# A change to a kernel

A Trainium2 kernel in raw Bass. Each change is traced through the code before it is run; then its result is given, and at the end why.

## The inputs

From the reference program:

~~~python
kernel_name = 'mk_xattn_ffn_d2_seqx_r8_4fec8c'
~~~

The reference program's inputs, by name, type and shape:

~~~text
x: float32 [4, 256, 256]
ctx_2048: float32 [4, 256, 256]
L0_ffn_gate_weight: float32 [64, 256]
L0_ffn_gate_up_proj: float32 [64, 192, 256]
L0_ffn_down_proj: float32 [64, 256, 96]
L1_ffn_w1: float32 [1024, 256]
L1_ffn_b1: float32 [1024]
L1_ffn_ln_g: float32 [1024]
L1_ffn_ln_b: float32 [1024]
L1_ffn_w2: float32 [256, 1024]
L1_ffn_b2: float32 [256]
~~~

## The kernel

This version passes the check below. Parts that the changes do not touch are left out, as marked.

~~~python
from contextlib import ExitStack
import concourse.bass as bass
from concourse import mybir
F32 = mybir.dt.float32
BF16 = mybir.dt.bfloat16
I32 = mybir.dt.int32
U32 = mybir.dt.uint32
ALU = mybir.AluOpType
ACT = mybir.ActivationFunctionType
AX = mybir.AxisListType
P = 128
BATCH, SEQ, D = 4, 256, 256
TOKENS = BATCH * SEQ
TILES = TOKENS // P
TPB = SEQ // P
KB = D // P
EXPERTS, INTER, TOPK = 64, 96, 4
HEADS = 16
HD = D // HEADS
INNER = 1024
IC = INNER // P
# ... lines 22 to 40 left out
FP8_MAX = 448.0
# ... lines 42 to 46 left out
INT_ROUND = 1.5 * 2.0 ** 23
# ... lines 48 to 53 left out
def build(nc, x_in, ctx_in, gate_in, wgu_in, wdn_in, w1_in, b1_in, g_in, lb_in, w2_in, b2_in, out):
    with ExitStack() as stack:
        def sb(name, shape, dt=F32):
            return stack.enter_context(nc.sbuf_tensor(name, shape, dt))
        sems = {}
        def sem(name):
            if name not in sems:
                sems[name] = stack.enter_context(nc.semaphore(name))
            return sems[name]
        xs = nc.dram_tensor("slot_rows", [ALL_SLOTS, D], F32, kind="Internal").ap()
        ys = nc.dram_tensor("expert_rows", [ALL_SLOTS, D], F32, kind="Internal").ap()
        bank = [stack.enter_context(nc.psum_tensor(f"bank{i}", [P, 512], F32)) for i in range(8)]
# ... lines 66 to 79 left out
        xn = take(TPB * D)
        xv = take(TPB * D)
# ... lines 82 to 92 left out
        KT = [take(HEADS * SEQ, BF16) for _ in range(BATCH)]
        take = carve(KEY_FREE * EW)
        w1f = take(KB * INNER)
        w2f = take(IC * D)
        w1m = take(KB * INNER)
        w1q = take(KB * INNER, BF16)
        w2q = take(IC * D, BF16)
        yg = take(TPB * TOPK * D)
        QT = take(TPB * HEADS * P, BF16)
        assert KEY_FREE * EW + 3 * 2048 + 2 * 1024 <= WEIGHT_FREE * EW
        b1b = take(INNER)
        lgb = take(INNER)
        lbb = take(INNER)
# ... lines 106 to 118 left out
        hb = w1f.rearrange("p (j n) -> p j n", j=TPB)
        sqj = w2f[:, 0:INNER]
        h2q = w2f[:, INNER:2 * INNER].bitcast(BF16)
        h2qT = w1m[:, 0:INNER].bitcast(BF16)
# ... lines 123 to 126 left out
        onehot = sb("onehot", [P, TILES, TOPK, EXPERTS], BF16)
        ident_f = sb("ident_f", [P, P])
        ident_b = sb("ident_b", [P, P], BF16)
        before_b = sb("before_b", [P, P], BF16)
        ones_b = sb("ones_b", [P, P], BF16)
# ... lines 132 to 141 left out
        rk = sb("rk", [P, TPB, TOPK, EXPERTS])
# ... lines 143 to 154 left out
        wsafe = sb("wsafe", [P, TILES * KB])
        wrec = sb("wrec", [P, TILES * KB])
        xsafe = sb("xsafe", [P, TPB * KB])
        xrec = sb("xrec", [P, TPB * KB])
        coef = sb("coef", [P, 2, TPB, KB, TPB])
        top8 = sb("top8", [P, TILES, 8])
        idx8 = sb("idx8", [P, TPB, 8], U32)
        idxf = sb("idxf", [P, TPB, TOPK])
        rank = sb("rank", [P, TPB, TOPK])
        spa = sb("spa", [P, TPB, TOPK])
        slot = sb("slot", [P, TILES, TOPK], I32)
        flagf = sb("flagf", [P, 1])
        flag = sb("flag", [P, 1], I32)
        nmax = sb("nmax", [P, TILES])
        zsum = sb("zsum", [P, TILES])
        ej = sb("ej", [P, EXPERTS])
        top4 = sb("top4", [P, TILES, TOPK])
        wsum = sb("wsum", [P, TILES])
        comb = sb("comb", [P, TILES, TOPK])
        snm = sb("snm", [P, TPB * HEADS])
# ... lines 175 to 189 left out
        hsc = sb("hsc", [P, 6, TPB])
        nbias = sb("nbias", [P, 1])
        hsq = sb("hsq", [P, TPB])
        GROUPS = [(0, 0, 1), (0, 1, 2)] + [(b, 0, TPB) for b in range(1, BATCH)]
# ... lines 194 to 197 left out
        def _(sp):
# ... lines 199 to 203 left out
            for i in range(4):
                n = MAIN // 4
                sp.dma_start(xs[i * n:(i + 1) * n, :].rearrange("(p k) d -> p k d", p=P),
                             zero[:].unsqueeze(1).to_broadcast([P, n // P, D])).then_inc(sem("slots_zeroed"), 16)
# ... lines 208 to 213 left out
            for i in range(2):
                sp.wait_ge(sem(f"rows_scattered{i}"), 16 * TILES * TOPK // 2)
# ... lines 216 to 253 left out
            with sp.If(spilled > 0):
# ... lines 255 to 258 left out
                for i in range(2):
                    sp.wait_ge(sem(f"spill_scattered{i}"), 16 * TILES * TOPK // 2)
                with sp.Fori(0, EXPERTS) as e:
# ... lines 262 to 265 left out
                    with sp.Fori(0, SPILL_CHUNKS) as c:
# ... lines 267 to 274 left out
                        sp.sem_inc(sem("spill_turns"), 1)
            sp.wait_ge(sem("y_done"), EXPERTS)
            sp.wait_ge(sem("flag_seen"), 1)
            for dst, src, n in ((b1b, b1_in, INNER), (lgb, g_in, INNER), (lbb, lb_in, INNER), (b2b, b2_in, D)):
                sp.dma_start(dst, src.rearrange("(o n) -> o n", o=1).to_broadcast([P, n])) \
# ... lines 280 to 286 left out
        def _(pool):
# ... lines 288 to 293 left out
            pool.memset(before_b[:], 1.0).then_inc(made, 1)
# ... lines 295 to 301 left out
            pool.affine_select(out=before_b[:], in_=before_b[:], compare_op=ALU.is_gt, fill=0.0, base=0,
# ... lines 303 to 305 left out
            pool.memset(ones_b[:], 1.0).then_inc(consts, 1)
# ... lines 307 to 309 left out
            for i in range(BATCH + 2):
                if i < BATCH:
                    o = i * TPB * D
                    v, m = cv[:, o:o + TPB * D], cm[:, o:o + TPB * D]
                    pool.wait_ge(sem("ctx_steps"), i + 1)
                    pool.tensor_tensor(v, v, m, ALU.add).then_inc(sem("ctx_rounded"), 1)
                    pool.wait_ge(sem("ctx_rounded"), i + 1)
                    pool.tensor_tensor(wq[:, o:o + TPB * D], v, m, ALU.subtract).then_inc(sem("wq_ready"), 1)
                if i < 2:
                    continue
                if i == 2:
                    pool.wait_ge(sem("slots_zeroed"), 16 * 4)
                b = i - 2
                pool.wait_ge(sem("slot_ready"), b + 1)
                for j in range(TPB):
                    t = b * TPB + j
                    for k in range(TOPK):
                        pool.indirect_dma_start(
                            out=xs[0:MAIN, :], out_offset=bass.IndirectOffsetOnAxis(ap=slot[:, t, k:k + 1], axis=0),
                            in_=x1n[:, b % 2, j, :], in_offset=None,
                            bounds_check=MAIN - 1, oob_is_err=False).then_inc(sem(f"rows_scattered{b % 2}"), 16)
            pool.wait_ge(sem("ctx_again"), 16)
            r4 = kr.rearrange("p (r d) -> p r d", d=HD)
            for b in range(BATCH):
# ... lines 334 to 339 left out
                pool.tensor_tensor(r4, k4, Kv[:, :, 0, :], ALU.subtract).then_inc(sem("k_rest"), 1)
# ... lines 341 to 344 left out
                pool.tensor_tensor(r4, r4, Kv[:, :, 1, :], ALU.subtract).then_inc(sem("k_rest"), 1)
# ... lines 346 to 353 left out
            with pool.If(spilled > 0):
                pool.wait_ge(sem("spill_zeroed"), 16 * ((ALL_SLOTS - MAIN) // P))
                for t in range(TILES):
                    pool.wait_ge(sem("spill_normed"), t + 1)
                    for k in range(TOPK):
# ... lines 359 to 364 left out
            def gather(b):
                if b >= 1:
                    pool.wait_ge(sem("combined"), TPB * b)
                for j in range(TPB):
                    at = [bass.IndirectOffsetOnAxis(ap=slot[:, b * TPB + j, k:k + 1], axis=0) for k in range(TOPK)]
                    for k in range(TOPK):
                        n = j * TOPK + k
# ... lines 372 to 374 left out
                    with pool.If(spilled > 0):
                        pool.wait_ge(sem(f"y_gathered{j}"), 16 * TOPK * (b + 1))
                        for k in range(TOPK):
                            n = j * TOPK + k
# ... lines 379 to 381 left out
                        pool.wait_ge(sem("spill_gathered"), 16 * TOPK * (b * TPB + j + 1))
                    pool.sem_inc(sem(f"y_here{j}"), 1)
# ... lines 384 to 391 left out
            def affine(c):
                pool.wait_ge(sem("hn_ready"), c + 1)
                pool.tensor_tensor(hb[:, 1, :], hb[:, 1, :], lgb, ALU.mult).then_inc(sem("gained"), 1)
                pool.wait_ge(sem("gained"), c + 1)
                pool.tensor_tensor(hb[:, 1, :], hb[:, 1, :], lbb, ALU.add).then_inc(sem("affine1_done"), 1)
                xc = x[:, c * TPB:(c + 1) * TPB, :]
                pool.tensor_tensor(xc, xc, b2b.unsqueeze(1).to_broadcast([P, TPB, D]), ALU.add) \
# ... lines 399 to 405 left out
            for i in range(BATCH + 1):
                if i + 1 < BATCH:
# ... lines 408 to 410 left out
                if i + 1 < BATCH:
                    values(i + 1)
        @block.tensor
        def _(pe):
# ... lines 415 to 417 left out
            pe.wait_ge(sem("cmaxb_ready"), 1)
            pe.matmul(bank[0][:, P:P + TILES * KB], cmaxb[:], ident_f[0:TILES * KB, 0:TILES * KB],
                      start=True, stop=True).then_inc(sem("cmax_spread"), 1)
            wv = wq.rearrange("p (t k d) -> p t k d", t=TILES, k=KB)
            xv4 = xq.rearrange("p (t k d) -> p t k d", t=TPB, k=KB)
            def ranks(b):
                pe.wait_ge(sem("onehot_ready"), b + 1)
                if b >= 1:
                    pe.wait_ge(sem("rank_read"), b)
                for j in range(TPB):
                    t = b * TPB + j
                    for tt in range(t + 1):
                        for k in range(TOPK):
                            ins = pe.matmul(bank[7][:, j * EXPERTS:(j + 1) * EXPERTS],
                                            before_b[:] if tt == t else ones_b[:], onehot[:, tt, k, :],
                                            start=(tt == 0 and k == 0), stop=(tt == t and k == TOPK - 1))
                ins.then_inc(sem("rank_ready"), 1)
            def products(b):
                pe.wait_ge(sem("wq_ready"), b + 1)
                if b >= 1:
                    pe.wait_ge(sem("wqT_copied"), b)
                for k in range(KB):
                    for j in range(TPB):
                        n = k * TPB + j
                        ins = pe.transpose(bf(bank[1][:, 0:256])[:, n * P:(n + 1) * P],
# ... lines 443 to 462 left out
            def router(b):
                pe.wait_ge(sem("x1n_ready"), TPB * (b + 1))
                if b >= 1:
                    pe.wait_ge(sem("x1nT_copied"), b)
                for j in range(TPB):
                    for k in range(KB):
                        n = j * KB + k
                        ins = pe.transpose(bank[5][:, n * P:(n + 1) * P], x1n[:, b % 2, j, k * P:(k + 1) * P],
                                           ident_f[:])
                ins.then_inc(sem("x1nT_ready"), 1)
                pe.wait_ge(sem("x1nT_copied"), b + 1)
                if b == 0:
                    pe.wait_ge(sem("gate_loaded"), 16)
                if b >= 1:
                    pe.wait_ge(sem("logits_copied"), b)
                for j in range(TPB):
                    for k in range(KB):
                        n = j * KB + k
                        ins = pe.matmul(bank[6][:, j * EXPERTS:(j + 1) * EXPERTS], x1nT[:, n * P:(n + 1) * P],
# ... lines 482 to 493 stand in the diff
                                    start=(tt == 0 and k == 0), stop=(tt == TILES - 1 and k == TOPK - 1))
            ins.then_inc(sem("counts_ready"), 1)
            pe.wait_ge(sem("counts_read"), 1)
            def turn_rows(e, u, again):
                pe.wait_ge(sem(f"rows_loaded{u % XBUF}"), (e // XBUF + 1) * 16 if isinstance(e, int) else
                           (e + (XBUF - u % XBUF)) * (16 // XBUF))
                if again:
                    pe.wait_ge(sem("xT_copied"), e - 1)
                for k in range(KB):
                    ins = pe.transpose(bank[u % 2][:, k * SLOTS:(k + 1) * SLOTS],
# ... lines 504 to 562 left out
            with pe.If(spilled > 0):
                n = SPILL_CHUNK
                with pe.Fori(0, EXPERTS) as e:
                    pe.wait_ge(sem("spill_weights"), e * 32 + 32)
                    pe.sem_inc(sem("spill_experts"), 1)
# ... lines 568 to 587 left out
            pe.sem_inc(sem("flag_seen"), 1)
            Qv = Q6.rearrange("p (t h r) -> p t h r", t=TPB, h=HEADS)
            U = len(UNITS)
            def turn_queries(b, g):
# ... lines 592 to 595 left out
                if g >= 2:
                    pe.wait_ge(sem(f"qT_copied{g % 2}"), 2 * b + 1)
# ... lines 598 to 601 left out
            def scores(b, u):
                qt, heads = UNITS[u]
                nk = (qt + 1) * P
                if u in (0, 4):
                    for i in range(2):
                        pe.wait_ge(sem(f"qT_copied{i}"), 2 * b + qt + 1)
# ... lines 608 to 641 left out
            def turn_back(b, qt):
                pe.wait_ge(sem("oT_copied"), TPB * b + qt + 1)
                if qt == 1 and b < BATCH - 1:
# ... lines 645 to 653 left out
                    pe.wait_ge(sem("h2qT_copied"), TPB * c)
                for n in range(TPB * KB):
                    ins = pe.transpose(bf(bank[7][:, 0:256])[:, n * P:(n + 1) * P], x3q[:, n * P:(n + 1) * P],
                                       ident_b[:])
                ins.then_inc(sem("x3qT_ready"), 1)
            def up(c, j):
                t = c * TPB + j
# ... lines 661 to 677 stand in the diff
                    pe.wait_ge(sem("h2qT_copied"), t)
                for k in range(IC):
                    ins = pe.transpose(bf(bank[7][:, :])[:, k * P:(k + 1) * P],
# ... lines 681 to 695 stand in the diff
                att, ffn, nxt, end = i < BATCH, 1 <= i <= BATCH, i + 1 < BATCH, i >= 2
                for h in range(2 * (U + 2)):
                    s, early = h // 2, h % 2 == 0
                    if att and h == AT["o0_turn"]:
                        turn_back(i, 0)
                    if i == 0 and h == AT["g_turn"]:
# ... lines 702 to 721 left out
                        up(i - 1, (h - AT["up"]) // 2)
        @block.scalar
        def _(act):
            copy = act.copy
            act.wait_ge(sem("var1_ready"), 1)
            act.activation(rstd[:], rstd[:], ACT.Sqrt).then_inc(sem("std1_ready"), 1)
            act.wait_ge(sem("wrec_ready"), 1)
            cvb = cv.rearrange("p (b d) -> p b d", d=P)
            cxb = ctx_a.rearrange("p (b d) -> p b d", d=P)
            for i in range(BATCH + 1):
                if 1 <= i:
                    act.wait_ge(sem("var2_ready"), i)
                    act.activation(rstd[:, (i - 1) * TPB:i * TPB], rstd[:, (i - 1) * TPB:i * TPB], ACT.Sqrt) \
                        .then_inc(sem("std2_ready"), 1)
                for b in ((0, 1) if i == 0 else (i + 1,)):
                    if b < BATCH:
                        for n in range(b * TPB * KB, (b + 1) * TPB * KB):
                            ins = act.activation(cvb[:, n, :], cxb[:, n, :], ACT.Copy, scale=wrec[:, n:n + 1])
                        ins.then_inc(sem("ctx_scaled"), 1)
                if i < BATCH:
                    act.wait_ge(sem("wqT_ready"), i + 1)
                    if i >= 1:
                        act.wait_ge(sem("fp8_product"), TPB * i)
                    act.copy(wqT, bf(bank[1][:, 0:256])).then_inc(sem("wqT_copied"), 1)
                    act.wait_ge(sem("xqT_ready"), i + 1)
                    act.copy(xqT, bf(bank[2][:, 0:256])).then_inc(sem("xqT_copied"), 1)
                if 1 <= i:
                    act.wait_ge(sem("x1nT_ready"), i)
# ... lines 750 to 753 left out
            for t in range(TILES):
                if t >= 1:
                    act.wait_ge(sem("z_ready"), t)
                act.activation(ej[:], logits[:, t, :], ACT.Exp, bias=nmax[:, t:t + 1], scale=1.0,
# ... lines 758 to 794 left out
            def root(out, var, scale, bias):
                act.activation(out, var, ACT.Ln, scale=scale, bias=bias).then_inc(sem("act_chain"), 1)
                rooted[0] += 1
                act.wait_ge(sem("act_chain"), rooted[0])
                return act.activation(out, out, ACT.Exp, scale=-0.5)
            def exps(b, u):
# ... lines 801 to 805 left out
                for i, h in enumerate(heads):
                    c = qt * HEADS + h
                    ins = act.activation(Pb[u % 2][:, i * nk:(i + 1) * nk], bank[u % 2][:, i * nk:(i + 1) * nk],
                                         ACT.Exp, bias=snm[:, c:c + 1], scale=1.0,
# ... lines 810 to 815 left out
            def query_parts(g, n):
# ... lines 817 to 824 left out
                src = (x2v if n == 0 else qrv)[:, rows, :].unsqueeze(2) \
                    .to_broadcast([P, (hi - lo) * HEADS, last - first, HD])
                act.copy(Qv[:, rows, first:last, :], src).then_inc(sem("q_parts"), 1)
            def copy_queries(b, g):
# ... lines 829 to 832 left out
                act.copy(QT[0:SROWS, o:o + 8 * P], bf(bank[5 + g % 2][0:SROWS, :])) \
                    .then_inc(sem(f"qT_copied{g % 2}"), 1)
# ... lines 835 to 840 left out
            for i in range(BATCH + 2):
                att, ffn, nxt, end = i < BATCH, 1 <= i <= BATCH, i + 1 < BATCH, i >= 2
                c = i - 1
                for h in range(2 * (U + 2)):
# ... lines 845 to 849 left out
                    for n in range(3):
                        if i == 0 and h == AT["g_part0"] + n:
                            query_parts(1, n)
                    if i == 0 and h == AT["g_copy"]:
                        copy_queries(0, 2)
                    if end and h - AT["h_turned"] in (0, 2):
# ... lines 856 to 862 stand in the diff
                        act.wait_ge(sem("x3_var"), c + 1)
                        root(xv2[:, 1, :], xv2[:, 0, :], 1.0, 0.0).then_inc(sem("x3_rooted"), 1)
                    if ffn and h == AT["x3_turned"]:
                        act.wait_ge(sem("x3qT_ready"), c + 1)
                        act.copy(x3qT, bf(bank[7][:, 0:256])).then_inc(sem("x3qT_copied"), 1)
                    if ffn and h == AT["acts"]:
                        act.preload_act_table_set(SILU)
                        for j in range(TPB):
                            act.wait_ge(sem("z_done"), 2 * (c * TPB + j + 1))
                            act.activation(hb[:, j, :], hb[:, j, :], ACT.Silu).then_inc(sem("silu_done"), 1)
                        for j in range(TPB):
                            act.wait_ge(sem("silu_done"), c * TPB + j + 1)
                            act.activation(hb[:, j, :], hb[:, j, :], ACT.Gelu).then_inc(sem("gelu_done"), 1)
# ... lines 876 to 881 left out
                    if ffn and h == AT["h_norm"]:
                        act.wait_ge(sem("h_rstd"), c + 1)
                        act.activation(hb[:, 1, :], hb[:, 1, :], ACT.Identity, scale=hv[:, 1, 1:2],
# ... lines 885 to 889 left out
                    if ffn and h == AT["h_sq"]:
                        for j in range(TPB):
                            act.wait_ge(sem(f"affine{j}_done"), c + 1)
                            act.activation(sqj, hb[:, j, :], ACT.Square, accum_out=hsq[:, j:j + 1]) \
                                .then_inc(sem("h_sq"), 1)
                            act.wait_ge(sem("h_sq"), c * TPB + j + 1)
                        root(hv[:, 4, :], hsq[:], 1.0 / INNER, eps[:, 0:1]).then_inc(sem("h_rms"), 1)
# ... lines 897 to 901 left out
        def _(dve):
            seq = [0]
            def then(ins):
                seq[0] += 1
                ins.then_inc(sem("dve_chain"), 1)
                dve.wait_ge(sem("dve_chain"), seq[0])
            def later(ins):
                seq[0] += 1
                ins.then_inc(sem("dve_chain"), 1)
# ... lines 911 to 917 left out
            dve.tensor_scalar(rstd[:], mv[:, :, 1], LN_EPS, None, ALU.add).then_inc(sem("var1_ready"), 1)
            dve.wait_ge(sem("ctx_loaded"), 16)
            cx = ctx_a.rearrange("p (b d) -> p b d", d=P)
            dve.tensor_reduce(cmax[:], cx, AX.X, ALU.max, apply_absolute_value=True).then_inc(sem("cmax_ready"), 1)
# ... lines 922 to 924 left out
            then(dve.tensor_reduce(cmax1[:], bank[0][0:TILES * KB, 0:P], AX.X, ALU.max))
            dve.tensor_copy(cmaxb[:], cmax1[:].to_broadcast([TILES * KB, P])).then_inc(sem("cmaxb_ready"), 1)
            dve.wait_ge(sem("cmax_spread"), 1)
            then(dve.tensor_scalar(wsafe[:], bank[0][:, P:P + TILES * KB], 1e-6, None, ALU.max))
            then(dve.reciprocal(wrec[:], wsafe[:]))
            dve.tensor_scalar(wrec[:], wrec[:], FP8_MAX, None, ALU.mult).then_inc(sem("wrec_ready"), 1)
            then(dve.tensor_scalar(wsafe[:], wsafe[:], 1.0 / FP8_MAX, None, ALU.mult))
# ... lines 932 to 934 left out
            def ctx_steps(b):
                o = b * TPB * D
                dve.wait_ge(sem("ctx_scaled"), b + 1)
                steps(cv[:, o:o + TPB * D], cm[:, o:o + TPB * D]).then_inc(sem("ctx_steps"), 1)
            xnb = xn.rearrange("p (b d) -> p b d", d=P)
            def quantize(b):
                for j in range(TPB):
                    t = b * TPB + j
                    ins = dve.tensor_scalar(xn[:, j * D:(j + 1) * D], x[:, t, :], mv[:, t, 0:1], rstd[:, t:t + 1],
                                            ALU.subtract, ALU.mult)
                then(ins)
                then(dve.tensor_reduce(xsafe[:], xnb, AX.X, ALU.max, apply_absolute_value=True))
                then(dve.tensor_scalar(xsafe[:], xsafe[:], 1e-4, None, ALU.max))
                then(dve.reciprocal(xrec[:], xsafe[:]))
                then(dve.tensor_scalar(xrec[:], xrec[:], FP8_MAX, None, ALU.mult))
                then(dve.tensor_tensor(xv.rearrange("p (b d) -> p b d", d=P), xnb,
                                       xrec[:].unsqueeze(2).to_broadcast([P, TPB * KB, P]), ALU.mult))
                then(steps(xv, xm))
                then(dve.tensor_tensor(xv, xv, xm, ALU.add))
                if b >= 1:
                    dve.wait_ge(sem("xqT_ready"), b)
                dve.tensor_tensor(xq, xv, xm, ALU.subtract).then_inc(sem("xq_ready"), 1)
                then(dve.tensor_scalar(xsafe[:], xsafe[:], 1.0 / FP8_MAX, None, ALU.mult))
                for j in range(TPB):
                    ins = dve.tensor_tensor(
                        coef[:, b % 2, j, :, :].rearrange("p k n -> p n k"),
                        xsafe[:, j * KB:(j + 1) * KB].unsqueeze(1).to_broadcast([P, TPB, KB]),
                        wsafe[:, b * TPB * KB:(b + 1) * TPB * KB].rearrange("p (n k) -> p n k", k=KB), ALU.mult)
                then(ins)
            def add_products(b):
                lo, hi = b * TPB, (b + 1) * TPB
                dve.wait_ge(sem("fp8_product"), TPB * (b + 1))
                for k in range(KB):
                    for t in range(lo, hi):
                        for n in range(TPB):
                            j = t - lo
                            ins = dve.scalar_tensor_tensor(
                                out=x[:, t, n * P:(n + 1) * P],
                                in0=bank[3 + j][:, k * SEQ + n * P:k * SEQ + (n + 1) * P],
                                scalar=coef[:, b % 2, j, k, n:n + 1], in1=x[:, t, n * P:(n + 1) * P],
                                op0=ALU.mult, op1=ALU.add)
                    if k == 0:
                        then(ins)
                ins.then_inc(sem("x1_ready"), 1)
                dve.wait_ge(sem("x1_ready"), b + 1)
                for t in range(lo, hi):
                    ins = dve.bn_stats(stats[:, t, :], x[:, t, :])
                then(ins)
                for t in range(lo, hi):
                    ins = dve.bn_aggr(mv[:, t, :], stats[:, t, :])
                then(ins)
                dve.tensor_scalar(rstd[:, lo:hi], mv[:, lo:hi, 1], LN_EPS, None, ALU.add) \
                    .then_inc(sem("var2_ready"), 1)
            def norm(b):
                lo, hi = b * TPB, (b + 1) * TPB
                dve.wait_ge(sem("std2_ready"), b + 1)
                then(dve.reciprocal(rstd[:, lo:hi], rstd[:, lo:hi]))
                if b >= 2:
                    dve.wait_ge(sem(f"rows_scattered{b % 2}"), 16 * TPB * TOPK * (b // 2))
                for t in range(lo, hi):
                    dve.tensor_scalar(x1n[:, b % 2, t - lo, :], x[:, t, :], mv[:, t, 0:1], rstd[:, t:t + 1],
                                      ALU.subtract, ALU.mult).then_inc(sem("x1n_ready"), 1)
            def choose(b):
# ... lines 998 to 1009 left out
                then(dve.tensor_copy(idxf[:], idx8[:, :, 0:TOPK]))
                for t in range(lo, hi):
                    ins = dve.tensor_tensor(onehot[:, t, :, :],
                                            iota_e[:].unsqueeze(1).to_broadcast([P, TOPK, EXPERTS]),
                                            idxf[:, t - lo, :].unsqueeze(2).to_broadcast([P, TOPK, EXPERTS]),
                                            ALU.is_equal)
                ins.then_inc(sem("onehot_ready"), 1)
                dve.wait_ge(sem("onehot_ready"), b + 1)
            def place(b):
                lo, hi = b * TPB, (b + 1) * TPB
                dve.wait_ge(sem("rank_ready"), b + 1)
                for t in range(lo, hi):
                    ins = dve.tensor_tensor(rk[:, t - lo, :, :], onehot[:, t, :, :],
                                            bank[7][:, (t - lo) * EXPERTS:(t - lo + 1) * EXPERTS].unsqueeze(1)
                                            .to_broadcast([P, TOPK, EXPERTS]), ALU.mult)
                ins.then_inc(sem("rank_read"), 1)
                then(dve.tensor_scalar(spa[:], idxf[:], float(SPILL - SLOTS), float(MAIN - SLOTS), ALU.mult, ALU.add))
                dve.wait_ge(sem("rank_read"), b + 1)
                then(dve.tensor_reduce(rank[:], rk[:], AX.X, ALU.add))
                then(dve.scalar_tensor_tensor(out=spa[:], in0=rank[:], scalar=float(SLOTS), in1=spa[:],
                                              op0=ALU.is_ge, op1=ALU.mult))
                then(dve.scalar_tensor_tensor(out=rank[:], in0=idxf[:], scalar=float(SLOTS), in1=rank[:],
                                              op0=ALU.mult, op1=ALU.add))
# ... lines 1033 to 1050 stand in the diff
            dve.tensor_copy(flag[:], flagf[:]).then_inc(sem("flag_ready"), 1)
            dve.sem_inc(sem("counts_read"), 1)
            dve.sem_inc(sem("stage_a_done"), 1)
            dve.tensor_tensor(top4[:], top8[:, :, 0:TOPK], top8[:, :, 0:1].to_broadcast([P, TILES, TOPK]),
                              ALU.subtract).then_inc(sem("top4_shifted"), 1)
            dve.wait_ge(sem("top4_shifted"), 1)
            dve.tensor_scalar(nmax[:], top8[:, :, 0], -1.0, None, ALU.mult).then_inc(sem("nmax_ready"), 1)
            dve.wait_ge(sem("z_ready"), TILES + 1)
            then(dve.reciprocal(zsum[:], zsum[:]))
            then(dve.tensor_tensor(top4[:], top4[:], zsum[:].unsqueeze(2).to_broadcast([P, TILES, TOPK]), ALU.mult))
            then(dve.tensor_reduce(wsum[:], top4[:], AX.X, ALU.add))
            then(dve.tensor_scalar(wsum[:], wsum[:], 1e-12, None, ALU.max))
            then(dve.reciprocal(wsum[:], wsum[:]))
            then(dve.tensor_tensor(comb[:], top4[:], wsum[:].unsqueeze(2).to_broadcast([P, TILES, TOPK]), ALU.mult))
# ... lines 1065 to 1099 left out
            def ternary(n):
                if n == 0:
                    dve.wait_ge(sem("ternary_loaded"), 16 * 2)
                    dve.tensor_reduce(wabs[:, 0:1], w1f, AX.X, ALU.add, apply_absolute_value=True) \
                        .then_inc(sem("wabs_ready"), 1)
                if n == 1:
                    dve.tensor_reduce(wabs[:, 1:2], w2f, AX.X, ALU.add, apply_absolute_value=True) \
                        .then_inc(sem("wabs_ready"), 1)
                if n == 3:
                    then(dve.tensor_scalar(winv[:], bank[4 + (WEIGHT_TURN * UNROLL + n) % 2][:, P:P + 2],
                                           1.0 / (INNER * D), 1e-5, ALU.mult, ALU.max))
                    then(dve.reciprocal(wscale[:], winv[:]))
                for k, (w, q, name) in enumerate(((w1f, w1q, "w1q_ready"), (w2f, w2q, "w2q_ready"))):
                    if n == 5 + 3 * k:
                        then(dve.tensor_scalar(w1m, w, wscale[:, k:k + 1], INT_ROUND, ALU.mult, ALU.add))
                    if n == 6 + 3 * k:
                        then(dve.tensor_scalar(w1m, w1m, INT_ROUND, -1.0, ALU.subtract, ALU.max))
# ... lines 1117 to 1129 left out
            with dve.If(spilled > 0):
# ... lines 1131 to 1136 left out
                dve.tensor_scalar(rstd[:], mv[:, :, 1], LN_EPS, None, ALU.add).then_inc(sem("spill_var"), 1)
# ... lines 1138 to 1140 left out
                for t in range(TILES):
                    if t >= 2:
                        dve.wait_ge(sem(f"spill_scattered{t % 2}"), 16 * TOPK * (t // 2))
                    dve.tensor_scalar(x1n[:, t % 2, 0, :], x[:, t, :], mv[:, t, 0:1], rstd[:, t:t + 1],
                                      ALU.subtract, ALU.mult).then_inc(sem("spill_normed"), 1)
# ... lines 1146 to 1157 left out
            def refine(est, var, tmp):
                then(dve.scalar_tensor_tensor(out=tmp, in0=est, scalar=-0.5, in1=est, op0=ALU.mult, op1=ALU.mult))
                then(dve.tensor_tensor(tmp, tmp, var, ALU.mult))
                return dve.scalar_tensor_tensor(out=est, in0=tmp, scalar=1.5, in1=est, op0=ALU.add, op1=ALU.mult)
            def combine(g):
                b, lo, hi = GROUPS[g]
                for j in range(lo, hi):
                    dve.wait_ge(sem(f"y_here{j}"), b + 1)
                    dve.wait_ge(sem(f"y_gathered{j}"), 16 * TOPK * (b + 1))
                for k in range(TOPK):
                    for j in range(lo, hi):
                        t, n = b * TPB + j, j * TOPK + k
                        ins = dve.scalar_tensor_tensor(out=x[:, t, :], in0=yg[:, n * D:(n + 1) * D],
                                                       scalar=comb[:, t, k:k + 1], in1=x[:, t, :],
                                                       op0=ALU.mult, op1=ALU.add)
                        if k == TOPK - 1:
# ... lines 1174 to 1189 left out
            def norm_queries(g):
                b, lo, hi = GROUPS[g]
                later(dve.tensor_scalar(qv[:, 0, lo:hi], qmv[:, lo:hi, 1], LN_EPS, float(HD), ALU.add, ALU.mult))
# ... lines 1193 to 1196 left out
                for j in range(lo, hi):
                    ins = dve.tensor_scalar(x2n[:, j * D:(j + 1) * D], x[:, b * TPB + j, :], qmv[:, j, 0:1],
                                            qv[:, 1, j:j + 1], ALU.subtract, ALU.mult)
                ins.then_inc(sem("q_rest"), 1)
                dve.wait_ge(sem("q_rest"), 3 * g + 1)
            def rest(g, n):
# ... lines 1203 to 1205 left out
                dve.tensor_tensor(qrv[:, rows, :], (x2v if n == 1 else qrv)[:, rows, :],
                                  Qv[:, rows, 0 if n == 1 else 3, :], ALU.subtract).then_inc(sem("q_rest"), 1)
                dve.wait_ge(sem("q_rest"), 3 * g + n + 1)
            def copy_queries(b, g):
                dve.wait_ge(sem("qT_ready"), 4 * b + g + 1)
                o = ((g // 2) * HEADS + (g % 2) * 8) * P
                dve.tensor_copy(QT[0:SROWS, o:o + 8 * P], bf(bank[5 + g % 2][0:SROWS, :])) \
                    .then_inc(sem(f"qT_copied{g % 2}"), 1)
            def largest(b, u):
# ... lines 1215 to 1217 left out
                dve.tensor_reduce(snm[:, c:c + nh], bank[u % 2][:].rearrange("p (h k) -> p h k", h=nh),
                                  AX.X, ALU.max, negate=True).then_inc(sem("snm_ready"), 1)
# ... lines 1220 to 1229 left out
            def add_attention(b, qt):
# ... lines 1231 to 1234 left out
                then(dve.tensor_tensor(on.rearrange("p (h d) -> p h d", d=HD),
                                       bank[7 - qt][:, 0:D].rearrange("p (h d) -> p h d", d=HD),
                                       sinv[:].unsqueeze(2).to_broadcast([P, HEADS, HD]), ALU.mult))
                dve.tensor_tensor(x[:, t, :], x[:, t, :], on, ALU.add).then_inc(sem("x3_ready"), 1)
                dve.wait_ge(sem("x3_ready"), t + 1)
# ... lines 1240 to 1244 left out
            def x3_stats(c):
                stat_rows(c, xmv, None)
                then(dve.tensor_scalar(xv2[:, 0, 0:TPB], xmv[:, :, 1], LN_EPS, None, ALU.add))
                then(dve.reciprocal(xv2[:, 3, 0:TPB], xv2[:, 0, 0:TPB]))
                then(dve.tensor_tensor(xv2[:, 3, 0:TPB], xv2[:, 3, 0:TPB], xmv[:, :, 1], ALU.mult))
                dve.tensor_scalar(xv2[:, 0, TPB:2 * TPB], xv2[:, 3, 0:TPB], LN_EPS, None, ALU.add) \
                    .then_inc(sem("x3_var"), 1)
                dve.wait_ge(sem("x3_var"), c + 1)
            def x3_quant(c):
                dve.wait_ge(sem("x3_rooted"), c + 1)
                then(refine(xv2[:, 1, :], xv2[:, 0, :], xv2[:, 2, :]))
                for j in range(TPB):
                    ins = dve.tensor_scalar(x3n[:, j * D:(j + 1) * D], x[:, c * TPB + j, :], xmv[:, j, 0:1],
                                            xv2[:, 1, j:j + 1], ALU.subtract, ALU.mult)
                then(ins)
                then(dve.tensor_reduce(xsc[:, 0, :], x3n.rearrange("p (j d) -> p j d", j=TPB), AX.X, ALU.max,
                                       apply_absolute_value=True))
                steps_of(xsc, xsc[:, 0, :], xv2[:, 1, TPB:2 * TPB])
                for j in range(TPB):
                    ins = dve.tensor_scalar(x3n[:, j * D:(j + 1) * D], x3n[:, j * D:(j + 1) * D],
                                            xsc[:, 3, j:j + 1], INT_ROUND, ALU.mult, ALU.add)
                then(ins)
                dve.tensor_scalar(x3q, x3n, INT_ROUND, 127.0, ALU.subtract, ALU.min).then_inc(sem("x3q_ready"), 1)
# ... lines 1268 to 1276 stand in the diff
            def inner_stats(c):
                for j in range(TPB):
                    dve.wait_ge(sem("gelu_done"), c * TPB + j + 1)
                    for n in range(2):
                        ins = dve.bn_stats(st2[:, 2 * j + n, :], hb[:, j, n * 512:(n + 1) * 512])
                then(ins)
# ... lines 1283 to 1285 left out
                later(dve.tensor_scalar(hv[:, 0, :], hmv[:, :, 1], LN_EPS, None, ALU.add))
            def inner_rstd(c):
                dve.wait_ge(sem("h_rooted"), c + 1)
                then(refine(hv[:, 1, :], hv[:, 0, :], hv[:, 2, :]))
                dve.scalar_tensor_tensor(out=nbias[:], in0=hmv[:, 1, 0:1], scalar=-1.0, in1=hv[:, 1, 1:2],
                                         op0=ALU.mult, op1=ALU.mult).then_inc(sem("h_rstd"), 1)
                then(dve.scalar_tensor_tensor(out=hb[:, 0, :], in0=hb[:, 0, :], scalar=hmv[:, 0, 0:1], in1=lgb,
                                              op0=ALU.subtract, op1=ALU.mult))
                dve.scalar_tensor_tensor(out=hb[:, 0, :], in0=hb[:, 0, :], scalar=hv[:, 1, 0:1], in1=lbb,
# ... lines 1295 to 1323 stand in the diff
            norm_queries(0)
            rest(0, 1)
            rest(0, 2)
            copy_queries(0, 1)
            dve.wait_ge(sem("ffn_loaded"), 16 * 4)
            for i in range(BATCH + 2):
                att, ffn, nxt, end = i < BATCH, 1 <= i <= BATCH, i + 1 < BATCH, i >= 2
# ... lines 1331 to 1381 left out
def kernel(**inputs):
# ... lines 1383 to 1390 left out
    a["L1_ffn_w1"] = a["L1_ffn_w1"].reshape(INNER, KB, P).transpose(2, 1, 0)
# ... lines 1392 to 1397 left out
    out = nc.dram_tensor("out_0", (BATCH, SEQ, D), F32, kind="ExternalOutput").ap()
# ... lines 1399 to 1401 left out
~~~

## The check

Each version is built for the chip and then run in the instruction-level simulator with its race detector on. The run must end, and the outputs must be finite and agree with the reference within bounds. A version can fail by a data race, a semaphore race, a deadlock, NaN or inf, wrong values, a read of memory that it has not written, or a refusal by the build. The simulator fills memory that was never written with NaN and refuses most reads of bytes that still belong to an earlier tile.

## Change 1, to the kernel above

~~~diff
--- before.py
+++ after.py
@@ -482,12 +482,12 @@
                                         gateT[:, k, :], start=(k == 0), stop=(k == KB - 1))
                 ins.then_inc(sem("logits_ready"), 1)
             for i in range(BATCH + 2):
+                if 1 <= i <= BATCH:
+                    router(i - 1)
                 if i >= 2:
                     ranks(i - 2)
                 if i < BATCH:
                     products(i)
-                if 1 <= i <= BATCH:
-                    router(i - 1)
             for tt in range(TILES):
                 for k in range(TOPK):
                     ins = pe.matmul(bank[1][:, 0:EXPERTS], ones_b[:], onehot[:, tt, k, :],
@@ -661,17 +661,17 @@
                 pe.wait_ge(sem("x3qT_copied"), c + 1)
                 if j == 0 and c >= 1:
                     pe.wait_ge(sem("out_ready"), TPB * c)
-                if j == 1:
-                    pe.wait_ge(sem("z_done"), 2 * t)
                 for n in range(2):
+                    if j == 1:
+                        pe.wait_ge(sem("z_done"), 2 * t - 1 + n)
                     for k in range(KB):
                         ins = pe.matmul(bank[5 + n][:, :], x3qT[:, (j * KB + k) * P:(j * KB + k + 1) * P],
                                         w1q[:, k * INNER + n * 512:k * INNER + (n + 1) * 512],
                                         start=(k == 0), stop=(k == KB - 1))
-                ins.then_inc(sem("up_ready"), 1)
+                    ins.then_inc(sem("up_ready"), 1)
             def turn_inner(c, j):
                 t = c * TPB + j
-                pe.wait_ge(sem("h2q_ready"), c + 1)
+                pe.wait_ge(sem("h2q_ready"), t + 1)
                 if j == 0 and c + 1 < BATCH:
                     pe.wait_ge(sem("x3_ready"), TPB * (c + 1) + 1)
                 if j == 1:
@@ -681,15 +681,17 @@
                                        h2q[:, j * INNER + k * P:j * INNER + (k + 1) * P], ident_b[:])
                 ins.then_inc(sem("h2qT_ready"), 1)
             def down(c):
-                if c + 2 < BATCH:
-                    pe.wait_ge(sem("qT_copied0"), 2 * (c + 3))
                 for j in range(TPB):
+                    if c + 2 < BATCH:
+                        pe.wait_ge(sem(f"qT_copied{j}"), 2 * (c + 3))
+                    if j == 1 and c + 1 < BATCH:
+                        pe.wait_ge(sem("x3_ready"), TPB * (c + 2))
                     pe.wait_ge(sem("h2qT_copied"), c * TPB + j + 1)
                     for k in range(IC):
-                        ins = pe.matmul(bank[5][:, j * D:(j + 1) * D],
+                        ins = pe.matmul(bank[5 + j][:, 0:D],
                                         h2qT[:, (j * IC + k) * P:(j * IC + k + 1) * P],
                                         w2q[:, k * D:(k + 1) * D], start=(k == 0), stop=(k == IC - 1))
-                ins.then_inc(sem("down_ready"), 1)
+                    ins.then_inc(sem("down_ready"), 1)
             turn_queries(0, 0)
             turn_queries(0, 1)
             for i in range(BATCH + 2):
@@ -856,7 +858,7 @@
                         j = (h - AT["h_turned"]) // 2
                         act.wait_ge(sem("h2qT_ready"), (c - 1) * TPB + j + 1)
                         if c >= 2:
-                            act.wait_ge(sem("down_ready"), c - 1)
+                            act.wait_ge(sem("down_ready"), TPB * (c - 1))
                         act.copy(h2qT[:, j * INNER:(j + 1) * INNER], bf(bank[7][:, :])) \
                             .then_inc(sem("h2qT_copied"), 1)
                     if ffn and h == AT["x3_root"]:
@@ -1033,18 +1035,18 @@
                 dve.tensor_tensor(slot[:, lo:hi, :], rank[:], spa[:], ALU.add).then_inc(sem("slot_ready"), 1)
             ctx_steps(0)
             for i in range(BATCH + 2):
+                if 1 <= i <= BATCH:
+                    add_products(i - 1)
+                if 1 <= i <= BATCH:
+                    norm(i - 1)
                 if i >= 2:
                     choose(i - 2)
-                if 1 <= i <= BATCH:
-                    add_products(i - 1)
                 if i < BATCH:
                     quantize(i)
                 if i >= 2:
                     place(i - 2)
                 if i + 1 < BATCH:
                     ctx_steps(i + 1)
-                if 1 <= i <= BATCH:
-                    norm(i - 1)
             dve.wait_ge(sem("counts_ready"), 1)
             then(dve.tensor_reduce(flagf[:], bank[1][:, 0:EXPERTS], AX.X, ALU.max))
             then(dve.tensor_scalar(flagf[:], flagf[:], SLOTS + 0.5, None, ALU.is_ge))
@@ -1268,9 +1270,9 @@
                 later(dve.tensor_scalar(xsc[:, 4, :], xsc[:, 2, :], winv[:, 0:1], None, ALU.mult))
             def inner(c, j):
                 t = c * TPB + j
-                dve.wait_ge(sem("up_ready"), t + 1)
                 dve.wait_ge(sem("dve_chain"), seq[0])
                 for n in range(2):
+                    dve.wait_ge(sem("up_ready"), 2 * t + n + 1)
                     dve.scalar_tensor_tensor(out=hb[:, j, n * 512:(n + 1) * 512], in0=bank[5 + n][:, :],
                                              scalar=xsc[:, 4, j:j + 1], in1=b1b[:, n * 512:(n + 1) * 512],
                                              op0=ALU.mult, op1=ALU.add).then_inc(sem("z_done"), 1)
@@ -1295,29 +1297,31 @@
                                          op0=ALU.mult, op1=ALU.add).then_inc(sem("affine0_done"), 1)
                 dve.wait_ge(sem("affine0_done"), c + 1)
             def inner_largest(c):
+                later(dve.tensor_reduce(hsc[:, 0, 0:1], hb[:, 0, :], AX.X, ALU.max, apply_absolute_value=True))
                 dve.wait_ge(sem("affine1_done"), c + 1)
-                then(dve.tensor_reduce(hsc[:, 0, :], hb, AX.X, ALU.max, apply_absolute_value=True))
+                then(dve.tensor_reduce(hsc[:, 0, 1:2], hb[:, 1, :], AX.X, ALU.max, apply_absolute_value=True))
             def inner_quant(c):
                 dve.wait_ge(sem("h_rms"), c + 1)
                 then(dve.tensor_scalar(hv[:, 3, :], hsq[:], 1.0 / INNER, LN_EPS, ALU.mult, ALU.add))
                 then(refine(hv[:, 4, :], hv[:, 3, :], hv[:, 5, :]))
                 steps_of(hsc, hsc[:, 0, :], hv[:, 4, :])
                 for j in range(TPB):
-                    ins = dve.tensor_scalar(hb[:, j, :], hb[:, j, :], hsc[:, 3, j:j + 1], INT_ROUND,
-                                            ALU.mult, ALU.add)
-                then(ins)
+                    dve.tensor_scalar(hb[:, j, :], hb[:, j, :], hsc[:, 3, j:j + 1], INT_ROUND, ALU.mult, ALU.add) \
+                        .then_inc(sem("h_steps"), 1)
                 if c >= 1:
                     dve.wait_ge(sem("h2qT_ready"), TPB * c)
-                dve.tensor_scalar(h2q, hb.rearrange("p j n -> p (j n)"), INT_ROUND, 127.0, ALU.subtract, ALU.min) \
-                    .then_inc(sem("h2q_ready"), 1)
+                for j in range(TPB):
+                    dve.wait_ge(sem("h_steps"), c * TPB + j + 1)
+                    dve.tensor_scalar(h2q[:, j * INNER:(j + 1) * INNER], hb[:, j, :], INT_ROUND, 127.0,
+                                      ALU.subtract, ALU.min).then_inc(sem("h2q_ready"), 1)
                 later(dve.tensor_scalar(hsc[:, 4, :], hsc[:, 2, :], winv[:, 1:2], None, ALU.mult))
             def finish(c):
                 dve.wait_ge(sem("x3_biased"), c + 1)
-                dve.wait_ge(sem("down_ready"), c + 1)
                 dve.wait_ge(sem("dve_chain"), seq[0])
                 for j in range(TPB):
                     t = c * TPB + j
-                    dve.scalar_tensor_tensor(out=x[:, t, :], in0=bank[5][:, j * D:(j + 1) * D],
+                    dve.wait_ge(sem("down_ready"), t + 1)
+                    dve.scalar_tensor_tensor(out=x[:, t, :], in0=bank[5 + j][:, 0:D],
                                              scalar=hsc[:, 4, j:j + 1], in1=x[:, t, :],
                                              op0=ALU.mult, op1=ALU.add).then_inc(sem("out_ready"), 1)
             combine(0)
~~~

### Trace

1. The diff, in order.
   - Hunk 1: the tensor stage-A loop. `router(i - 1)` moves ahead of `ranks(i - 2)` and `products(i)`. Banks 1, 5, 6, 7; semaphores `x1n_ready`, `x1nT_ready`, `x1nT_copied`, `logits_ready`, `wqT_ready`.
   - Hunk 2: `up` increments `up_ready` once per n and waits `z_done` at `2 * t - 1 + n`; banks 5 and 6. `turn_inner` waits `h2q_ready` at `t + 1`.
   - Hunk 3: `down` writes `bank[5 + j][:, 0:D]` with one `down_ready` per j, and has new waits on `qT_copied{j}` and `x3_ready`.
   - Hunk 4: the scalar wait on `down_ready` becomes `TPB * (c - 1)`.
   - Hunk 5: the vector stage-A loop. `add_products` and `norm` move ahead of `choose`.
   - Hunk 6: `inner` waits `up_ready` per n.
   - Hunk 7: `inner_largest` splits its reduce, `inner_quant` adds `h_steps` and writes `h2q` in halves, and `finish` reads `bank[5 + j]`.

2. Hunk 1, first trips. At i=0 the tensor queue runs `products(0)` only, since `1 <= i` and `i >= 2` are both false. At i=1 it now runs `router(0)` and then `products(1)`. Before the change it ran `products(1)` and then `router(0)`. At i=2 it is `router(1)`, `ranks(0)`, `products(2)`. The last trips are i=4: `router(3)`, `ranks(2)`; and i=5: `ranks(3)`.

3. What `router(0)` needs. It opens with `pe.wait_ge(sem("x1n_ready"), TPB * (b + 1))`, value 2. It then transposes into bank 5 and increments `x1nT_ready` to 1. Next comes `pe.wait_ge(sem("x1nT_copied"), b + 1)`, value 1, in the middle of the function. Everything later on the tensor queue, `products(1)` included, sits behind that wait, because an engine's wait holds its own instruction stream.

4. Can `x1n_ready` reach 2? On the vector queue at i=1, `add_products(0)` waits `fp8_product` >= 2, which `products(0)` of the tensor trip i=0 supplies. It then increments `var2_ready` to 1. Scalar trip i=1 starts with `act.wait_ge(sem("var2_ready"), i)`, value 1, and increments `std2_ready`. `norm(0)` waits `std2_ready` >= 1 and increments `x1n_ready` twice. Its moved position helps here, and `b >= 2` is false. This wait is met, so `router(0)` reaches its transposes.

5. Who meets `x1nT_copied` >= 1? The scalar loop is not in the diff. Its trip i=0 has no `1 <= i` part. In trip i=1 the printed order is:
   - `std2_ready`;
   - the `cvb` scaling for b=2;
   - under `if i < BATCH:`, `act.wait_ge(sem("wqT_ready"), i + 1)`, value 2;
   - the two copies;
   - only afterwards, `if 1 <= i: act.wait_ge(sem("x1nT_ready"), i)`, followed by lines left out.

   The copy out of bank 5 therefore comes after the scalar engine has passed `wqT_ready` >= 2.

6. Who raises `wqT_ready` to 2? It announces the transposes of `wq` into bank 1, which only `products(b)` issues, once per b. The scalar side reads bank 1 by `act.copy(wqT, bf(bank[1][:, 0:256]))` after waiting i+1, so the value is 1 after `products(0)` and 2 after `products(1)`. `products(1)` stands behind `router(0)` on the tensor queue.

   The waits close a ring. The tensor engine holds at `x1nT_copied` >= 1 inside `router(0)`. The scalar engine holds at `wqT_ready` >= 2 before it can copy x1nT.

7. Is there a way out through the unseen lines? The increment of `x1nT_copied` is not printed. Could the vector queue make it instead, in `choose`? `choose(0)` runs at vector i=2, after `add_products(1)`, which waits `fp8_product` >= 4. That count needs `products(1)`, so this route is blocked by the same ring. The scalar copies for i=1 cannot be earlier either, since the wait for `x1nT_ready` is printed after the `i < BATCH` block. Scalar trip i=0 cannot hold it, because there is nothing in bank 5 to read then: `var2_ready` 1, `std2_ready` 1 and hence `x1n_ready` 2 come only with scalar trip i=1. No way out appears.

8. Does the old order avoid it? There `products(1)` came before `router(0)`, so `wqT_ready` reached 2 and `xqT_ready` 2 while the scalar engine was in its `i < BATCH` block. The engine then went on to the x1nT copy. That order matches the scalar queue; the new one crosses it.

9. Hunk 5 on its own. `norm(i - 1)` now precedes `quantize(i)`. For i=1 the vector engine waits for `std2_ready` 1, which the scalar engine gives before any wait on bank 1, so no cycle starts there. `norm(2)` waits `rows_scattered0` >= 128, fed by `slot_ready` 1 from `place(0)` at i=2, while `norm(2)` is at i=3. The pool needs `ctx_steps` >= 3 first, given at i=1. That part closes.

10. Hunks 2 and 6. For t=1, n=0 waits `z_done` >= 1 (bank 5 read for t=0) and n=1 waits 2 (bank 6 read). For t=7 the values are 13 and 14. `up_ready` counts 2t+n+1, with two increments per t, ending at 16. These agree.

11. Hunks 3, 4 and 7. `down_ready` ends at 8, and `finish` waits t+1. The scalar wait at c=2 asks for 2, meaning `down(0)` has both halves. `down(0)` with j=1 uses bank 6, which `add_attention` reads as `bank[7 - qt]` for qt=1; the wait `x3_ready` >= 4 covers block 1's second tile. `h_steps` reaches 2c+j+1 before each half of `h2q` is written, and `h2q_ready` reaches t+1 for `turn_inner`. In `inner_largest` the first reduce reads `hb[:, 0, :]`, after `affine0_done` is waited for. Other users of `up_ready` and `down_ready` may sit in lines left out; the printed ones fit.

12. Weighing. The half-wise hand-offs of the FFN hold on the printed lines. The ring in steps 5 and 6 involves two in-order instruction streams and is met on every schedule, in the second trip of stage A, before any FFN code runs. The forecast is that tensor and scalar stop on each other and the run does not end.

Verdict before the run: it deadlocks (chance of passing: 3 in 100).

### Result

The version deadlocked.

~~~text
DeadlockException: Deadlock detected!
simulate(): machine quiescent with 17 timeline(s) still parked — deadlock:
  core 0 I-1176: parked on SemWait { wait: SyncWait { sync_type: semaphore, id: 176, ant_name: Some("x1nT_copied"), wait_mode: sem_ge_imm, wait_value: Some(1), wait_reg: None }, receive_overhead_ns: 12 }
  core 0 I-3844: parked on SemWait { wait: SyncWait { sync_type: semaphore, id: 168, ant_name: Some("wqT_ready"), wait_mode: sem_ge_imm, wait_value: Some(2), wait_reg: None }, receive_overhead_ns: 4 }
  core 0 I-4614: parked on SemWait { wait: SyncWait { sync_type: semaphore, id: 173, ant_name: Some("fp8_product"), wait_mode: sem_ge_imm, wait_value: Some(4), wait_reg: None }, receive_overhead_ns: 7 }
[cut]
~~~

## Trying a fix

Steps 5 and 6 found it: `x1nT_copied` >= 1 holds the tensor engine in `router(0)`, and `wqT_ready` >= 2 holds the scalar engine. `fp8_product` >= 4 is the vector wait in `add_products(1)` from step 7. The message is cut after these three.

~~~diff
--- before.py
+++ after.py
@@ -483,10 +483,10 @@
                 ins.then_inc(sem("logits_ready"), 1)
             for i in range(BATCH + 2):
+                if i < BATCH:
+                    products(i)
                 if 1 <= i <= BATCH:
                     router(i - 1)
                 if i >= 2:
                     ranks(i - 2)
-                if i < BATCH:
-                    products(i)
             for tt in range(TILES):
                 for k in range(TOPK):
~~~

`products(i)` now raises `wqT_ready` before `router(i - 1)` waits for `x1nT_copied`, in the scalar engine's order, and the router stays ahead of `ranks`. `quantize(i)` precedes `place(i - 2)` on the vector queue, so the late `ranks` should close no new ring. The remaining risk is the FFN part, which the stop hid: the new `x3_ready` wait in `down` rests on left-out call positions, though its printed counts agree. Chance of passing: 82 in 100.

The patched version passed the check.

The run confirms that `products(i)` ahead of `router(i - 1)` ends the ring; the patched version was not run on a chip. The patch cures the fault and adds no wait. It gives up the router's lead over `products` and also puts `ranks(i - 2)` behind `products(i)`, which it preceded both before and after the change; the router's lead over `ranks`, the early `norm` and the FFN hunks stay. Those hunks passed together, none tested alone. The note on `x3_ready` was a risk that rested on left-out call positions.

## Why change 1 failed

The deciding rule comes from the code: each engine's stream holds at its wait, and the tensor and scalar streams took the same pair of hand-offs in opposite order. Before the change `products(i)` stood ahead of `router(i - 1)`, which matched the scalar loop. A chip would hang too (not run): the Trainium skill's page "Debugging Trainium Hangs" lists an unsatisfiable set of semaphore waits as a usual cause of a hang.

The trace in hindsight. The forecast of the trace was right, and steps 5 and 6 decided it. Step 7's count recounts as 2 * (1 + 1).

Steps 5 to 7 rested on left-out lines for the increments of `x1nT_copied` and `wqT_ready`; the parked waits bear out the ring they inferred. Step 9's view that the early `norm` closes no cycle held: the failing run had got past `norm(0)`, and the patched version, which keeps that move, ran to its end, `norm(2)` included. Its reason, "before any wait on bank 1", is true only within scalar trip i=1: trip i=0 already waits for `wqT_ready` >= 1, which `products(0)` meets without any `norm`. Step 7 also counts `var2_ready` 1 among what comes only with scalar trip i=1; the vector engine gives it in `add_products(0)`, and that trip waits for it. Its conclusion stands, since `std2_ready` 1 does come from that trip. The FFN counts in steps 10 and 11 were not reached by the failing run; the patched version keeps those hunks as they were and passed with them, though no run took one of them alone.

To carry over. When calls are reordered in one engine's loop and a call both signals and waits for the reply inside itself, check the order in which the replying engine meets its own waits; that call must not precede, in its own stream, work which the replying engine waits for before replying.
